# A change to a kernel

A Trainium2 kernel in raw Bass. Each change is traced through the code before it is run; then its result is given, and at the end why.

## The inputs

The reference program's inputs, by name, type and shape:

~~~text
x: float32 [16, 64, 128]
ctx_1024: float32 [16, 64, 128]
_lenS2: int32 [16]
mask_BxSxS2_ik0: int32 [16, 64, 64]
L0_xattn_wq: float32 [128, 128]
L0_xattn_bq: float32 [128]
L0_xattn_wk: float32 [128, 128]
L0_xattn_bk: float32 [128]
L0_xattn_wv: float32 [128, 128]
L0_xattn_bv: float32 [128]
L0_xattn_wo: float32 [128, 128]
L0_xattn_bo: float32 [128]
L0_ffn_router_w: float32 [4, 128, 4]
L0_ffn_router_b: float32 [4, 4]
L0_ffn_ln_g: float32 [4, 4, 128]
L0_ffn_ln_b: float32 [4, 4, 128]
L0_ffn_w1: float32 [4, 4, 128, 512]
L0_ffn_b1: float32 [4, 4, 512]
L0_ffn_w2: float32 [4, 4, 512, 128]
L0_ffn_b2: float32 [4, 4, 128]
L1_xattn_Wq: float32 [128, 128]
L1_xattn_bq: float32 [128]
L1_xattn_Wk: float32 [128, 128]
L1_xattn_bk: float32 [128]
L1_xattn_Wv: float32 [128, 128]
L1_xattn_bv: float32 [128]
L1_xattn_Wo: float32 [128, 128]
L1_xattn_bo: float32 [128]
L1_ffn_gate_w: float32 [128, 8]
L1_ffn_gate_b: float32 [8]
L1_ffn_w1: float32 [8, 128, 512]
L1_ffn_b1: float32 [8, 512]
L1_ffn_w2: float32 [8, 512, 128]
L1_ffn_b2: float32 [8, 128]
L2_xattn_wq: float32 [16, 8, 8]
L2_xattn_bq: float32 [16, 8]
L2_xattn_wk: float32 [16, 8, 8]
L2_xattn_bk: float32 [16, 8]
L2_xattn_wv: float32 [16, 8, 8]
L2_xattn_bv: float32 [16, 8]
L2_xattn_wo: float32 [128, 128]
L2_xattn_bo: float32 [128]
L2_ffn_Wr: float32 [128, 8]
L2_ffn_br: float32 [8]
L2_ffn_W1: float32 [8, 128, 512]
L2_ffn_b1: float32 [8, 512]
L2_ffn_W2: float32 [8, 512, 128]
L2_ffn_b2: float32 [8, 128]
L3_xattn_wq: float32 [128, 128]
L3_xattn_wk: float32 [128, 128]
L3_xattn_wv: float32 [128, 128]
L3_xattn_wo: float32 [128, 128]
L3_xattn_bo: float32 [128]
L3_ffn_Wq: float32 [128, 128]
L3_ffn_Wk: float32 [128, 128]
L3_ffn_Wv: float32 [128, 128]
L3_ffn_Wo: float32 [128, 128]
L3_ffn_g1: float32 [128]
L3_ffn_b1: float32 [128]
L3_ffn_g2: float32 [128]
L3_ffn_b2: float32 [128]
L3_ffn_Wg: float32 [128, 8]
L3_ffn_W1: float32 [8, 128, 64]
L3_ffn_W2: float32 [8, 64, 128]
~~~

## The kernel

This version passes the check below. Parts that the changes do not touch are left out, as marked.

~~~python
from contextlib import ExitStack
import concourse.bass as bass
from concourse import mybir
F32 = mybir.dt.float32
I32 = mybir.dt.int32
ALU = mybir.AluOpType
ACT = mybir.ActivationFunctionType
AX = mybir.AxisListType.X
P = 128
BATCH, SEQ = 16, 64
TILES = BATCH * SEQ // P
HEADS, HD = 16, 8
# ... lines 13 to 19 left out
LAYERS0, E0, E8 = 4, 4, 8
CACHE, SELF = 3, 4
# ... lines 22 to 24 left out
B1_L0, LNG_L0, LNB_L0, B1_L1 = 0, 64, 80, 96
B1_L2, BQ, BK, BV = 128, 160, 166, 172
# ... lines 27 to 32 stand in the diff
    with ExitStack() as ctx:
        def sb(name, shape, dt=F32):
            return ctx.enter_context(nc.sbuf_tensor(name, shape, dt))
        def sem(name):
            return ctx.enter_context(nc.semaphore(name))
        x = sb("x", [P, TILES, P])
        cur = sb("cur", [P, TILES, P])
        xh = sb("xh", [P, TILES, P])
        curT = sb("curT", [P, TILES * P])
        xhT = sb("xhT", [P, TILES * P])
# ... lines 43 to 47 left out
        ctxT = sb("ctxT", [P, TILES * P])
        keys_all = sb("keys_all", [P, 2, TILES * SEQ])
        cacheV = sb("cacheV", [SEQ, BATCH, P])
        nat = sb("nat", [P, 12, P])
        wat = sb("wat", [P, 20, P])
        rows8 = sb("rows8", [P, 3, HD])
        bt_rows = sb("bt_rows", [P, 2, P])
        bt = sb("bt", [P, 256])
        bcast = sb("bcast", [P, 4, P])
        bo = sb("bo", [1, 4, P])
        out_bias = sb("out_bias", [P, 4, P])
        bv_wide = sb("bv_wide", [P, 3, P])
# ... lines 60 to 66 left out
        ident = sb("ident", [P, P])
        ones = sb("ones", [P, P])
# ... lines 69 to 96 left out
        values_all = sb("values_all", [P, BATCH, HEADS // 2, 2 * (HD + 1)])
# ... lines 98 to 103 left out
        on = sb("on", [P, HEADS, HD])
        oT = sb("oT", [P, P])
        stat8 = sb("stat8", [P, TILES, 6])
        mv8 = sb("mv8", [P, TILES, 2])
        ve8 = sb("ve8", [P, TILES])
        rstd8 = sb("rstd8", [P, TILES])
# ... lines 110 to 120 left out
        ps = ctx.enter_context(nc.psum_tensor("ps", [P, 8, 512], F32))
        hid = [ps[:, c, :] for c in range(4)]
        bankA, bankB = ps[:, 6, :], ps[:, 7, :]
# ... lines 124 to 130 left out
        S = {n: sem(n) for n in names}
# ... lines 132 to 138 left out
        tile_values = bankA[:, 2 * P:4 * P]
        def pview(a, par):
            n, j, k = shape(a)
            return prob[par][:, 0:HEADS * k].rearrange("p (i j k) -> p i j k", i=n, k=k)
# ... lines 143 to 152 stand in the diff
                t = 2 * pair + 1
                body(t + 2, t + 1, t, t - 1, t + 3, 1)
                body(t + 3, t + 2, t + 1, t, t + 4, 0)
            for t in range(5, TILES + 1):
                at(t)
        def V(a, t):
            return TILES * a + t + 1
        def W(a, t, half=1):
            if a == CACHE:
                return TILES * a + 2 * t + half + 1
            return TILES * (a + (a > CACHE)) + t + 1
        def halves(a):
            return [(0, slice(0, 2)), (1, slice(2, 4))] if a == CACHE else [(1, slice(0, 2))]
        def wait(eng, name, value):
            if not isinstance(value, int) or value > 0:
                eng.wait_ge(S[name], value)
        @block.sync
        def _(sp):
            sp.dma_start(ctx_tok[:], A["ctx_1024"].rearrange("b s d -> (b s) d").rearrange("(t p) d -> p t d", p=P)).then_inc(S["in_ctx"], 16)
            for slot, n in enumerate(("wq", "wk", "wv", "wo")):
                sp.dma_start(nat[:, slot, :], A[f"L0_xattn_{n}"]).then_inc(S["in_w0"], 16)
# ... lines 174 to 219 left out
            dst = out.rearrange("b s d -> (b s) d").rearrange("(t p) d -> p t d", p=P)
# ... lines 221 to 225 left out
        def _(pool):
# ... lines 227 to 260 left out
            pool.memset(values_all[:], 0.0).then_inc(S["c_pool"], 1)
            pool.wait_ge(S["c_pool"], 12)
            pool.memset(values_all[0:SEQ, :, :, HD:HD + 1], 1.0).then_inc(S["c_pool"], 1)
            pool.memset(values_all[SEQ:P, :, :, 2 * HD + 1:2 * HD + 2], 1.0).then_inc(S["c_pool"], 1)
            pool.wait_ge(S["c_pool"], 14)
            pool.wait_ge(S["c_b_sb"], 1)
            pool.tensor_copy(bv_wide[:], bt[:, BV:BV + 3, None].broadcast_to([P, 3, P])).then_inc(S["c_bvw"], 1)
            pool.wait_ge(S["c_dve"], 1)
            def mult(o, a, b):
                return pool.tensor_tensor(o, a, b, ALU.mult)
            def power(v, s, e, n, name, val):
                pool.wait_ge(S[name + "mv"], val)
# ... lines 273 to 279 stand in the diff
                        if isinstance(f, int) and f == 0:
                            if a < CACHE:
                                pool.wait_ge(S["k_sb"], 2 * (a + 1))
                            if a < SELF:
                                pool.wait_ge(S["ob_sb"], a + 1)
                        kv, full = kview(a, par), [P, 2, HEADS // 2, SEQ]
                        hm = m8[:, None, :, None].broadcast_to(full)
                        if a <= CACHE:
                            old = keys_all[:, :, bass.ds(f * SEQ, SEQ)]
                            last = mult(kv[:, :, :, 0:SEQ], old[:, :, None, :].broadcast_to(full), hm)
                        if a < CACHE:
                            last.then_inc(S["a_kbd"], 1)
                        if a != SELF:
                            pool.wait_ge(S["a_xn"], V(a, f))
                            tile = x[:, bass.ds(f, 1), :]
                            pool.tensor_tensor(tile, tile, out_bias[:, a:a + 1, :], ALU.add).then_inc(S["a_bo"], 1)
                    if nn is not None:
                        o = 1 - par
                        power(mv[o][:, 1:2], rstd[o][:], ve[o][:], 1, "a_", V(a, nn))
                    if f is not None and a >= CACHE:
                        pool.wait_ge(S["a_qk_sb"], V(a, f))
                        k0 = SEQ if a == CACHE else 0
                        mult(kv[:, :, :, k0:k0 + SEQ], kT[par][:, :, None, :].broadcast_to(full), hm).then_inc(S["a_kbd"], 1)
                    if c is not None and a < CACHE:
                        wait(pool, "a_o", V(a, c) - 2)
                        pool.nop(nofuse=True)
                        pool.tensor_copy(vbd[par][:], values_all[:, bass.ds(c * 2, 2), :, :]).then_inc(S["a_vb"], 1)
                    if c is not None and a == CACHE:
                        wait(pool, "a_o", V(a, c) - 2)
                        pool.nop(nofuse=True)
# ... lines 310 to 319 stand in the diff
                     m16[:, :, None].broadcast_to([P, HEADS, HD])).then_inc(S["c_bd"], 1)
            def unit(l, h, last=False):
                v = 2 * l + h
                if h == 0:
# ... lines 324 to 326 left out
                    gb = bt[:, LNG_L0:LNB_L0 + 16].rearrange("p (w l e) -> p w l e", w=2, e=E0)
                    pool.tensor_copy(lay_gb[:], gb[:, :, bass.ds(l, 1), :].rearrange("p w o e -> p w (o e)")
                                     ).then_inc(S["lay_pool"], 1)
                    pool.wait_ge(S["lay_pool"], l + 1)
# ... lines 331 to 343 stand in the diff
            with pool.Fori(1, LAYERS0 - 1) as l:
                for h in range(2):
# ... lines 346 to 355 stand in the diff
                mult(keys_all[:, s], keys_all[:, s], past_k[:].rearrange("p t k -> p (t k)")).then_inc(S["c_cache"], 1)
# ... lines 357 to 366 stand in the diff
        def _(act):
            def copy(o, i):
                return act.activation(o, i, ACT.Copy)
            def ld(dst, src, s):
                act.dma_start(dst, src).then_inc(S[s], 16)
# ... lines 372 to 379 left out
            for g in range(2):
                act.wait_ge(S["c_cT"], g + 1)
                copy(ctxT[:, 512 * g:512 * g + 512], ps[:, 5 + g, :]).then_inc(S["c_c_sb"], 1)
# ... lines 383 to 391 stand in the diff
                    act.wait_ge(S["c_b_sb"], 1)
# ... lines 393 to 418 stand in the diff
                        act.wait_ge(S["a_xT"], V(a, f))
                        turned = bankA[:, 0:P].rearrange("p (b k) -> p b k", b=2)
                        if a == SELF:
                            copy(xnT[par][:], turned[:, :, None, :].broadcast_to([P, 2, 2, SEQ])).then_inc(S["a_xT_sb"], 1)
                        else:
                            copy(xnT[par][:, :, 0, :], turned).then_inc(S["a_xT_sb"], 1)
                    if c is not None:
                        for half, banks in halves(a):
                            act.wait_ge(S["a_sub"], W(a, c, half))
                            pv = pview(a, par)[:, banks]
                            act.activation(pv, pv, ACT.Exp, scale=SCALE).then_inc(S["a_exp"], 1)
                    if f is not None:
                        if a >= CACHE:
                            wait(act, "a_kbd", V(a, f) - 2)
                        act.wait_ge(S["a_qk"], V(a, f))
# ... lines 434 to 463 left out
                    def turned_out():
                        if p is not None:
                            act.wait_ge(S["a_oT"], V(a, p))
                            copy(oT[:], bankB[:, 256:384]).then_inc(S["a_oT_sb"], 1)
                    if a == CACHE:
                        turned_out()
                    if c is not None:
                        wait(act, "a_o", V(a, c) - 1)
                        turned_probs(0)
                    if a != CACHE:
                        turned_out()
# ... lines 475 to 487 stand in the diff
            def turned_gates(count, bank, e, half):
                act.wait_ge(S["g_cT"], count)
                copy(combT[0:e, 512 * half:512 * half + 512], ps[0:e, bank, :]).then_inc(S["g_cT_sb"], 1)
            def gates_T(m, e):
                for g in range(2):
                    turned_gates(2 * m - UNITS + g + 1, 6 + g, e, g)
            def hidden(step, parity, col, func, first=False):
                if not first:
                    wait(act, "e_y", step - 1)
                for c in range(CH):
                    act.wait_ge(S["e_h"], 4 * step + c + 1)
                    act.activation(hs[parity][:, c, :], hid[c], func, bias=lay_b1[:, col + c:col + c + 1]).then_inc(S["e_h_sb"], 1)
            def biases(col, n, count, used=None):
                if used is not None:
                    act.wait_ge(S["e_h_sb"], used)
# ... lines 503 to 512 stand in the diff
                    transposed(2 * u + 1, 6, curT[:, cols])
                    transposed(2 * u + 2, 7, xhT[:, cols])
                elif part == 1:
                    gates(u, E0, slice(HALF * h, HALF * h + HALF))
                else:
                    turned_gates(u + 1, 7, E0, h)
            def unit(l, h, last=False):
                v = 2 * l + h
                if h == 0:
                    biases(B1_L0 + 16 * l, 16, l + 1, None if isinstance(l, int) and l == 0 else CH * E0 * v)
                for e in range(E0):
# ... lines 524 to 530 stand in the diff
            with act.Fori(1, LAYERS0 - 1) as l:
                for h in range(2):
                    unit(l, h)
# ... lines 534 to 564 stand in the diff
            pe.wait_ge(S["in_ctx"], 16)
            for t in range(TILES):
                last = pe.transpose(ps[:, 5 + t // 4, (t % 4) * P:(t % 4 + 1) * P], ctx_tok[:, t, :], ident[:])
                if t % 4 == 3:
                    last.then_inc(S["c_cT"], 1)
            pe.wait_ge(S["in_w0"], 16 * 4)
            def weights(g):
# ... lines 572 to 605 stand in the diff
                if a < CACHE:
                    pe.wait_ge(S["v_sb"], 4 * a + 4)
                pe.wait_ge(S["ob_sb"], a + 1)
# ... lines 609 to 617 stand in the diff
                    wait(pe, "a_qk_sb", V(a, f) - 1)
                    if a >= CACHE:
                        wait(pe, "a_v", TILES * (a - CACHE) + f - 1)
                    pe.transpose(bankA[:, 0:P], xn[par][:], ident[:]).then_inc(S["a_xT"], 1)
# ... lines 622 to 628 left out
                def new_values(s, o):
                    for b in range(2):
                        dst = tile_values[:, b * P:(b + 1) * P]
# ... lines 632 to 637 left out
                def score(s, o, between=None):
# ... lines 639 to 643 left out
                    for i in range(n):
                        half, h0 = i * j // 8, i * j % 8
# ... lines 646 to 687 left out
                def body(f, s, c, p, nn, par):
# ... lines 689 to 694 left out
                    if f is not None:
                        pe.wait_ge(S["a_xT_sb"], V(a, f))
# ... lines 697 to 708 left out
                    if c is not None:
                        turn(c, par, range(1, GROUPS[a]))
                    if f is not None and a < SCORES_FIRST:
# ... lines 712 to 727 stand in the diff
                                     start=True, stop=True)
                last.then_inc(S["g_logits"], 1)
# ... lines 730 to 738 left out
            def gates_T(m, e):
                pe.wait_ge(S["g_comb"], m + 1)
                for g in range(2):
                    turn_gates(g, 6 + g, e)
                pe.wait_ge(S["g_cT_sb"], 2 * m - UNITS + 2)
# ... lines 744 to 748 left out
            def hidden(step, slot, loads, src, first=False):
                if loads is not None:
                    pe.wait_ge(S[f"in_w1_{slot}"], loads)
                for c in range(CH):
                    if not first:
                        wait(pe, "e_h_sb", 4 * step + c - 3)
                    pe.matmul(hid[c], lhsT=w1s[slot][:, c * P:(c + 1) * P], rhs=src, start=True, stop=True
                              ).then_inc(S["e_h"], 1)
            def outputs(step, parity, slot, loads, first=False):
                pe.wait_ge(S["e_h_sb"], 4 * step + 4)
                if loads is not None:
                    pe.wait_ge(S[f"in_w2_{slot}"], loads)
                if not first:
                    wait(pe, "e_acc", step - 1)
                for k in range(4):
                    for c in range(CH):
# ... lines 765 to 781 stand in the diff
                elif part == 1:
                    pe.wait_ge(S["n_T_sb"], 2 * u + 2)
                    router(curT, bass.ds(l * E0, E0), E0, range(HALF * h, HALF * h + HALF))
                else:
                    pe.wait_ge(S["g_comb"], u + 1)
                    turn_gates(h, 7, E0)
            def unit(l, h, last=False):
                v = 2 * l + h
                for e in range(E0):
# ... lines 791 to 796 left out
                    if e == 2 and not last:
                        lead(v + 1, l + h, 1 - h, 1)
                    if not (isinstance(v, int) and v == 0 and e == 0):
                        outputs(E0 * v + e - 1, (e - 1) % 2, (e - 1) % E0, 16 * (l + 1) if h == 0 and e > 0
# ... lines 801 to 808 stand in the diff
                for h in range(2):
                    unit(l, h)
            for h in range(2):
                unit(LAYERS0 - 1, h, last=(h == 1))
# ... lines 813 to 829 stand in the diff
                gated_bias(b2_l12[:, m - GATE_L1, :], E8)
# ... lines 831 to 858 stand in the diff
                    k = 4 * s + c
# ... lines 860 to 867 stand in the diff
                        last = pe.matmul(ps[:, 6 + s, k * P:(k + 1) * P], lhsT=hs[s][:, c, k * P:(k + 1) * P],
# ... lines 869 to 871 left out
        def _(dve):
            def link(ins, name, value):
                ins.then_inc(S[name], 1)
                dve.wait_ge(S[name], value)
            dve.wait_ge(S["c_id"], 3)
            dve.tensor_reduce(m8[:], m16[:].rearrange("p (i j) -> p j i", j=HEADS // 2), AX, ALU.add).then_inc(S["c_dve"], 1)
# ... lines 878 to 885 left out
            dve.tensor_tensor(past_k[:], iota_k[:, None, :].broadcast_to([P, TILES, SEQ]),
                              len_half[:, :, None].broadcast_to([P, TILES, SEQ]), ALU.is_lt).then_inc(S["c_past"], 1)
# ... lines 888 to 894 stand in the diff
                def stats(t, par):
                    link(dve.bn_stats(stat[par][:], src[:, bass.ds(t, 1), :].rearrange("p o d -> p (o d)")), "a_stat", V(a, t))
                    dve.nop(nofuse=True)
                    dve.bn_aggr(mv[par][:], stat[par][:]).then_inc(S["a_mv"], 1)
                def normal(t, par):
                    dve.wait_ge(S["a_mv"], V(a, t))
                    dve.wait_ge(S["a_rstd"], V(a, t))
                    wait(dve, "a_xT", V(a, t) - 2)
# ... lines 903 to 909 left out
                def maxima(s, par):
                    for half, banks in halves(a):
                        dve.wait_ge(S["a_s"], W(a, s, half))
# ... lines 913 to 942 left out
                def residual(p):
                    dve.wait_ge(S["a_y"], V(a, p))
                    if a != SELF:
                        dve.wait_ge(S["a_bo"], V(a, p))
                    tile = src[:, bass.ds(p, 1), :].rearrange("p o d -> p (o d)")
                    dve.tensor_tensor(tile, bankB[:, 384:512], tile, ALU.add).then_inc(S["a_res"], 1)
                def body(f, s, c, p, nn, par):
# ... lines 950 to 957 left out
                    if nn is not None:
                        normal(nn, 1 - par)
                    if s is not None and a != CACHE:
# ... lines 961 to 969 stand in the diff
                dve.nop(nofuse=True)
# ... lines 971 to 980 stand in the diff
                lg, two, key, sel, ex, cb = (v[:, tiles, 0:e] for v in (g_log, g_two, g_key, g_sel, g_exp, comb))
                most, tmp, total = (v[:, tiles] for v in (g_max, g_tmp, g_sum))
# ... lines 983 to 1012 left out
                else:
                    link(dve.memset(seen[:, 0, :], 0.0), "n_aff", 1)
                    for t in range(1, TILES):
                        link(dve.tensor_tensor(seen[:, t, :], seen[:, t - 1, :], g_sel[:, t - 1, :], ALU.add), "n_aff", t + 1)
                    dve.tensor_tensor(cb, ex, wide(total), ALU.mult).then_inc(S["g_rank"], 1)
# ... lines 1018 to 1022 left out
            def gated_sum(step, half, e, dst, parity=None, same=False):
                dve.wait_ge(S["e_y"], step + 1)
                wait(dve, "e_acc", step if same else step - 1)
                for k in range(HALF):
                    t = HALF * half + k
                    last = dve.scalar_tensor_tensor(out=dst[:, t, :],
                                                    in0=ps[:, 4 + (half if parity is None else parity), k * P:(k + 1) * P],
# ... lines 1030 to 1041 stand in the diff
                link(dve.tensor_reduce(g_tmp[:, tiles], comb[:, tiles, 0:E0], AX, ALU.add), "g_csum", u + 1)
            def unit(l, h, last=False):
# ... lines 1044 to 1046 left out
                for k in range(HALF):
                    t = HALF * h + k
                    ins = dve.scalar_tensor_tensor(out=cur[:, t, :], in0=cur[:, t, :], scalar=g_tmp[:, t:t + 1],
                                                   in1=ps[:, 6, k * P:(k + 1) * P], op0=ALU.mult, op1=ALU.add)
                link(ins, "g_init", v + 1)
                if not last:
                    unit_norm(v + 1, 1 - h)
                for e in range(E0):
# ... lines 1055 to 1061 stand in the diff
            with dve.Fori(1, LAYERS0 - 1) as l:
                for h in range(2):
                    unit(l, h)
            for h in range(2):
                unit(LAYERS0 - 1, h, last=(h == 1))
# ... lines 1067 to 1074 stand in the diff
                for g in range(2):
                    last = dve.tensor_tensor(x[:, 4 * g:4 * g + 4, :], ps[:, 6 + g, :].rearrange("p (t d) -> p t d", d=P),
                                             x[:, 4 * g:4 * g + 4, :], ALU.add)
                link(last, "g_init", m + 1)
                with dve.Fori(0, E8) as e:
# ... lines 1080 to 1095 stand in the diff
                    k = 4 * s + c
                    dve.wait_ge(S["l3_h_sb"], k + 1)
                    dve.wait_ge(S["l3_gate"], k + 1)
                    dve.tensor_tensor(hs[s][:, c, :], ps[:, 4 + k % 2, :], hs[s][:, c, :], ALU.mult).then_inc(S["l3_gated"], 1)
                dve.wait_ge(S["l3_res"], 1)
                dve.wait_ge(S["l3_y"], s + 1)
                dve.tensor_tensor(x[:, 4 * s:4 * s + 4, :], ps[:, 6 + s, :].rearrange("p (t d) -> p t d", d=P),
                                  x[:, 4 * s:4 * s + 4, :], ALU.add).then_inc(S["l3_x"], 1)
SMALL_LOADS = 18
WEIGHT_LOADS = 16
# ... lines 1106 to 1122 left out
~~~

## The check

Each version is built for the chip and then run in the instruction-level simulator with its race detector on. The run must end, and the outputs must be finite and agree with the reference within bounds. A version can fail by a data race, a semaphore race, a deadlock, NaN or inf, wrong values, a read of memory that it has not written, or a refusal by the build. The simulator fills memory that was never written with NaN and refuses most reads of bytes that still belong to an earlier tile.

## Change 1, to the kernel above

~~~diff
--- before.py
+++ after.py
@@ -27,6 +27,8 @@
 UNITS = 2 * LAYERS0
 HALF = TILES // 2
 GATE_L1, GATE_L2, GATE_L3 = UNITS, UNITS + 1, UNITS + 2
+NORM_A, NORM_U0, NORM_B, NORM_L1 = 0, 1, 2, UNITS + 2
+NORM_L2, NORM_MID, NORM_L3 = NORM_L1 + 2, NORM_L1 + 4, NORM_L1 + 6
 STEP_L1 = 2 * LAYERS0 * E0
 STEP_L2 = STEP_L1 + 2 * E8
 def build(nc, A, out):
@@ -143,10 +145,12 @@
         def kview(a, par):
             k = shape(a)[2]
             return kbd[par][:, 0:HEADS * k].rearrange("p (s j k) -> p s j k", s=2, k=k)
-        def attention_tiles(a, eng, body):
+        def attention_tiles(a, eng, body, extra=None):
             def at(t):
                 ok = [t + d if 0 <= t + d < TILES else None for d in (2, 1, 0, -1, 3)]
                 body(*ok, t % 2)
+                if extra is not None:
+                    extra(t)
             for t in range(-3, 1):
                 at(t)
             with eng.Fori(0, 2) as pair:
@@ -273,7 +277,7 @@
                 pool.tensor_tensor(e, v, epow[:, TILES:TILES + n], ALU.add).then_inc(S[name + "ve"], 1)
                 pool.wait_ge(S[name + "ve"], val)
                 pool.tensor_tensor(s, e, epow[:, 0:n], ALU.pow).then_inc(S[name + "rstd"], 1)
-            def attention(a):
+            def attention(a, extra):
                 def body(f, s, c, p, nn, par):
                     if f is not None:
                         wait(pool, "a_s", W(a, f) - (4 if a == CACHE else 2))
@@ -310,10 +314,13 @@
                         pool.tensor_copy(vca[par][0:SEQ, :, :, 0:HD],
                                          cacheV[:, bass.ds(c * 2, 2), :].rearrange("k b (h d) -> k b h d", d=HD)
                                          ).then_inc(S["a_vpast"], 1)
-                attention_tiles(a, pool, body)
-            def norm(k, tiles=slice(0, TILES)):
-                power(mv8[:, tiles, 1], rstd8[:, tiles], ve8[:, tiles], tiles.stop - tiles.start, "n_", k + 1)
-            attention(0)
+                attention_tiles(a, pool, body, extra)
+            def norm(k, h):
+                tiles = slice(HALF * h, HALF * h + HALF)
+                power(mv8[:, tiles, 1], rstd8[:, tiles], ve8[:, tiles], HALF, "n_", k + 1)
+            def at(steps):
+                return lambda t: norm(*steps[t]) if t in steps else None
+            attention(0, at({6: (NORM_A, 0), 8: (NORM_U0, 0)}))
             pool.wait_ge(S["in_wt"], 16 * WEIGHT_LOADS)
             for n in range(3):
                 mult(nat[:, 4 + n, :].rearrange("p (h d) -> p h d", d=HD), rows8[:, n:n + 1, :].broadcast_to([P, HEADS, HD]),
@@ -331,13 +338,12 @@
                 pool.wait_ge(S["n_T_sb"], 2 * v + 2)
                 for e in range(E0):
                     if e == 2 and not last:
-                        norm(v + 2, slice(HALF * (1 - h), HALF * (2 - h)))
+                        norm(v + 3, 1 - h)
                     wait(pool, "e_h", CH * (E0 * v + e - 1))
                     pool.nop(nofuse=True)
                     pool.tensor_scalar(xe[e % 2][:], xhT[:, 512 * h:512 * h + 512], lay_gb[:, 0, e:e + 1], lay_gb[:, 1, e:e + 1],
                                        ALU.mult, ALU.add).then_inc(S["e_xe"], 1)
-            norm(0)
-            norm(1, slice(0, HALF))
+            norm(NORM_B, 1)
             pool.wait_ge(S["c_b_sb"], 2)
             for h in range(2):
                 unit(0, h)
@@ -346,10 +352,10 @@
                     unit(l, h)
             for h in range(2):
                 unit(LAYERS0 - 1, h, last=(h == 1))
-            attention(1)
-            norm(GATE_L1 + 1)
-            attention(2)
-            norm(GATE_L2 + 1)
+            attention(1, at({6: (NORM_L1, 0)}))
+            norm(NORM_L1 + 1, 1)
+            attention(2, at({6: (NORM_L2, 0)}))
+            norm(NORM_L2 + 1, 1)
             pool.wait_ge(S["c_past"], 4)
             pool.wait_ge(S["k_sb"], 8)
             for s in range(2):
@@ -357,10 +363,9 @@
             pool.wait_ge(S["in_cv"], 16)
             mult(cacheV[:], cacheV[:], past_v[0:SEQ, :, None].broadcast_to([SEQ, BATCH, P])).then_inc(S["c_cache"], 1)
             pool.wait_ge(S["c_cache"], 3)
-            attention(CACHE)
-            norm(GATE_L3 + 1)
-            attention(SELF)
-            norm(GATE_L3 + 2)
+            attention(CACHE, at({6: (NORM_MID, 0)}))
+            attention(SELF, at({-2: (NORM_MID + 1, 1), 6: (NORM_L3, 0)}))
+            norm(NORM_L3 + 1, 1)
             pool.wait_ge(S["a_res"], TILES * 5)
             pool.tensor_tensor(x[:], x[:], cur[:], ALU.add).then_inc(S["l3_res"], 1)
         @block.scalar
@@ -383,9 +388,9 @@
             def weights(g):
                 act.wait_ge(S["c_wT"], g + 1)
                 slot = [0, 8, 12][g]
-                copy(wat[:, slot:slot + 4, :], (bankB if g else ps[:, 0, :]).rearrange("p (m n) -> p m n", n=P)
+                copy(wat[:, slot:slot + 4, :], ps[:, min(g, 1), :].rearrange("p (m n) -> p m n", n=P)
                      ).then_inc(S["c_w_sb"], 1)
-            def context(a):
+            def context_keys(a):
                 if a == 0:
                     act.wait_ge(S["c_bT"], 1)
                     copy(bt[:, P:2 * P], bankB[:, 0:P]).then_inc(S["c_b_sb"], 1)
@@ -393,26 +398,29 @@
                 act.wait_ge(S["k_ps"], a + 1)
                 for s in range(2):
                     if a == CACHE:
-                        copy(keys_all[:, s], ps[:, 4 + s, :]).then_inc(S["k_sb"], 1)
+                        copy(keys_all[:, s], ps[:, s, :]).then_inc(S["k_sb"], 1)
                     else:
-                        act.activation(keys_all[:, s], ps[:, 4 + s, :], ACT.Identity,
+                        act.activation(keys_all[:, s], ps[:, s, :], ACT.Identity,
                                        bias=bt[:, BK + 2 * a + s:BK + 2 * a + s + 1]).then_inc(S["k_sb"], 1)
-                if a < CACHE:
-                    for g in range(4):
-                        act.wait_ge(S["v_ps"], 4 * a + g + 1)
-                        for half in range(2):
-                            r = slice(64 * half, 64 * half + 64)
-                            v = ps[r, g, :].rearrange("p (b c g d) -> p b c g d", b=4, g=2, d=HD)[:, :, :, half, :]
-                            last = copy(values_all[r, 4 * g:4 * g + 4, :, (HD + 1) * half:(HD + 1) * half + HD], v)
-                        last.then_inc(S["v_sb"], 1)
+            def context_values(a, groups):
+                for g in groups if a < CACHE else ():
+                    act.wait_ge(S["v_ps"], 4 * a + g + 1)
+                    for half in range(2):
+                        r = slice(64 * half, 64 * half + 64)
+                        v = ps[r, 2 + g, :].rearrange("p (b c g d) -> p b c g d", b=4, g=2, d=HD)[:, :, :, half, :]
+                        last = copy(values_all[r, 4 * g:4 * g + 4, :, (HD + 1) * half:(HD + 1) * half + HD], v)
+                    last.then_inc(S["v_sb"], 1)
+            def context_bias(a):
                 act.wait_ge(S["ob_ps"], a + 1)
-                copy(out_bias[:, a, :], bankA[:, 0:P]).then_inc(S["ob_sb"], 1)
+                copy(out_bias[:, a, :], ps[:, 0, 0:P]).then_inc(S["ob_sb"], 1)
                 if a == 1:
-                    copy(bt[:, 0:P], bankA[:, P:2 * P]).then_inc(S["c_b_sb"], 1)
+                    copy(bt[:, 0:P], ps[:, 0, P:2 * P]).then_inc(S["c_b_sb"], 1)
             weights(0)
             act.wait_ge(S["c_pool"], 14)
-            context(0)
-            def attention(a):
+            context_keys(0)
+            context_values(0, range(4))
+            context_bias(0)
+            def attention(a, extra=None):
                 def body(f, s, c, p, nn, par):
                     if f is not None:
                         wait(act, "a_s", W(a, f) - (4 if a == CACHE else 2))
@@ -475,13 +483,21 @@
                     if c is not None:
                         for q in range(1, GROUPS[a]):
                             turned_probs(q)
-                attention_tiles(a, act, body)
+                attention_tiles(a, act, body, extra)
             def transposed(count, bank, dst):
                 act.wait_ge(S["n_T"], count)
                 copy(dst, ps[:, bank, :]).then_inc(S["n_T_sb"], 1)
-            def tokens_T(m):
-                for g in range(2):
-                    transposed(2 * m + g + 1, 6 + g, xhT[:, 512 * g:512 * g + 512])
+            def tokens_T(m, g):
+                transposed(2 * m + g + 1, 6 + g, xhT[:, 512 * g:512 * g + 512])
+            def next_context(a, m):
+                def extra(t):
+                    if t == 7:
+                        context_keys(a + 1)
+                    if t == 8:
+                        if m is not None:
+                            tokens_T(m, 0)
+                        context_values(a + 1, range(2))
+                return extra
             def gates(m, e, tiles=slice(0, TILES)):
                 act.wait_ge(S["g_sub"], m + 1)
                 act.activation(g_exp[:, tiles, 0:e], g_exp[:, tiles, 0:e], ACT.Exp).then_inc(S["g_ex"], 1)
@@ -503,10 +519,8 @@
                     act.nop(nofuse=True)
                 act.activation(lay_b1[:, 0:n], bt[:, bass.ds(col, n)], ACT.Copy).then_inc(S["lay_act"], 1)
                 act.wait_ge(S["lay_act"], count)
-            attention(0)
-            context(1)
-            weights(1)
-            act.wait_ge(S["c_b_sb"], 2)
+            attention(0, next_context(0, None))
+            context_values(1, range(2, 4))
             def lead(u, h, part):
                 cols = slice(512 * h, 512 * h + 512)
                 if part == 0:
@@ -524,7 +538,11 @@
                     hidden(E0 * v + e, e % 2, e * CH, ACT.Gelu)
                     if e > 0 and not last:
                         lead(v + 1, 1 - h, e - 1)
-            for part in range(3):
+            lead(0, 0, 0)
+            context_bias(1)
+            weights(1)
+            act.wait_ge(S["c_b_sb"], 2)
+            for part in range(1, 3):
                 lead(0, 0, part)
             for h in range(2):
                 unit(0, h)
@@ -534,31 +552,33 @@
             for h in range(2):
                 unit(LAYERS0 - 1, h, last=(h == 1))
             for a, m, base, table in ((1, GATE_L1, STEP_L1, B1_L1), (2, GATE_L2, STEP_L2, B1_L2)):
-                attention(a)
-                context(a + 1)
+                attention(a, next_context(a, m))
+                context_values(a + 1, range(2, 4))
+                context_bias(a + 1)
                 if a == 1:
                     weights(2)
-                tokens_T(m)
-                gates(m, E8)
+                tokens_T(m, 1)
                 laid = LAYERS0 + E8 * (m - GATE_L1) + 1
                 biases(table, CH, laid, CH * base)
                 hidden(base, 0, 0, ACT.Relu)
+                gates(m, E8)
+                hidden(base + 1, 1, 0, ACT.Relu)
                 gates_T(m, E8)
-                hidden(base + 1, 1, 0, ACT.Relu)
                 with act.Fori(1, E8) as e:
                     biases(table + CH * e, CH, laid + e, CH * (base + 2 * e))
                     for h in range(2):
                         hidden(base + 2 * e + h, h, 0, ACT.Relu)
-            attention(CACHE)
-            attention(SELF)
-            tokens_T(GATE_L3)
-            gates(GATE_L3, E8)
-            for s in range(2):
+            def relu(s):
                 for c in range(CH):
                     act.wait_ge(S["l3_h"], 4 * s + c + 1)
                     act.activation(hs[s][:, c, :], hid[c], ACT.Relu).then_inc(S["l3_h_sb"], 1)
-                if s == 0:
-                    gates_T(GATE_L3, E8)
+            attention(CACHE)
+            attention(SELF, lambda t: tokens_T(GATE_L3, 0) if t == 8 else None)
+            tokens_T(GATE_L3, 1)
+            relu(0)
+            gates(GATE_L3, E8)
+            relu(1)
+            gates_T(GATE_L3, E8)
         @block.tensor
         def _(pe):
             pe.wait_ge(S["c_id"], 3)
@@ -572,34 +592,36 @@
                 if g == 1:
                     pe.wait_ge(S["c_bd"], 3)
                 for m in range(4):
-                    last = pe.transpose((bankB if g else ps[:, 0, :])[:, m * P:(m + 1) * P], nat[:, 4 * g + m, :], ident[:])
+                    last = pe.transpose(ps[:, min(g, 1), m * P:(m + 1) * P], nat[:, 4 * g + m, :], ident[:])
                 last.then_inc(S["c_wT"], 1)
-            def context(a):
-                wk, wv, wo = (wat[:, 4 * a + n, :] for n in (1, 2, 3))
+            def context_keys(a):
+                wk = ident if a == CACHE else wat[:, 4 * a + 1, :]
                 if a == 0:
                     pe.wait_ge(S["in_tab"], 16 * 10)
                     pe.transpose(bankB[:, 0:P], bt_rows[:, 1, :], ident[:]).then_inc(S["c_bT"], 1)
-                if a == 1:
-                    pe.transpose(bankA[:, P:2 * P], bt_rows[:, 0, :], ident[:])
                 seqs = ctxT[:].rearrange("p (t b k) -> p b t k", b=2, k=SEQ)
                 for s in range(2):
                     for b in range(2):
-                        last = pe.matmul(ps[64 * b:64 * b + 64, 4 + s, :].rearrange("p (t k) -> p t k", k=SEQ),
-                                         lhsT=(ident if a == CACHE else wk)[:, 64 * s:64 * s + 64], rhs=seqs[:, b],
-                                         start=True, stop=True)
+                        last = pe.matmul(ps[64 * b:64 * b + 64, s, :].rearrange("p (t k) -> p t k", k=SEQ),
+                                         lhsT=wk[:, 64 * s:64 * s + 64], rhs=seqs[:, b], start=True, stop=True)
                 last.then_inc(S["k_ps"], 1)
+            def context_values(a, groups):
+                for g in groups if a < CACHE else ():
+                    for b in range(4 * g, 4 * g + 4):
+                        for half in range(2):
+                            last = pe.matmul(ps[64 * half:64 * half + 64, 2 + g, (b % 4) * P:(b % 4 + 1) * P],
+                                             lhsT=ctxT[:, SEQ * b:SEQ * b + SEQ], rhs=wat[:, 4 * a + 2, :], start=True, stop=True)
+                    last.then_inc(S["v_ps"], 1)
+            def context_bias(a):
+                pe.wait_ge(S["k_sb"], 2 * a + 2)
+                if a == 1:
+                    pe.transpose(ps[:, 0, P:2 * P], bt_rows[:, 0, :], ident[:])
+                if a == 0:
+                    pe.wait_ge(S["c_bvw"], 1)
+                    pe.wait_ge(S["in_bo"], 16 * 4)
                 if a < CACHE:
-                    for b in range(BATCH):
-                        for half in range(2):
-                            last = pe.matmul(ps[64 * half:64 * half + 64, b // 4, (b % 4) * P:(b % 4 + 1) * P],
-                                             lhsT=ctxT[:, SEQ * b:SEQ * b + SEQ], rhs=wv, start=True, stop=True)
-                        if b % 4 == 3:
-                            last.then_inc(S["v_ps"], 1)
-                    if a == 0:
-                        pe.wait_ge(S["c_bvw"], 1)
-                        pe.wait_ge(S["in_bo"], 16 * 4)
-                    pe.matmul(bankA[:, 0:P], lhsT=bv_wide[:, a, :], rhs=wo, start=True, stop=False)
-                pe.matmul(bankA[:, 0:P], lhsT=ones[0:1, :], rhs=bo[:, a, :], start=(a == CACHE), stop=True
+                    pe.matmul(ps[:, 0, 0:P], lhsT=bv_wide[:, a, :], rhs=wat[:, 4 * a + 3, :], start=True, stop=False)
+                pe.matmul(ps[:, 0, 0:P], lhsT=ones[0:1, :], rhs=bo[:, a, :], start=(a == CACHE), stop=True
                           ).then_inc(S["ob_ps"], 1)
             def context_read(a):
                 pe.wait_ge(S["k_sb"], 2 * a + 2)
@@ -609,9 +631,11 @@
             weights(0)
             pe.wait_ge(S["c_w_sb"], 1)
             pe.wait_ge(S["c_c_sb"], 2)
-            context(0)
+            context_keys(0)
+            context_values(0, range(4))
+            context_bias(0)
             context_read(0)
-            def attention(a):
+            def attention(a, extra):
                 wq, wk, wv, wo = (wat[:, 4 * a + n, :] for n in range(4))
                 def front_x(f, par):
                     pe.wait_ge(S["a_xn"], V(a, f))
@@ -712,16 +736,28 @@
                         score(f, par, p)
                     elif p is not None and (a != CACHE or c is None):
                         out_y(p)
-                attention_tiles(a, pe, body)
+                attention_tiles(a, pe, body, extra)
                 pe.wait_ge(S["a_res"], TILES * (a + 1))
             def turn_half(src, half, bank):
                 for k in range(HALF):
                     last = pe.transpose(ps[:, bank, k * P:(k + 1) * P], src[:, HALF * half + k, :], ident[:])
                 last.then_inc(S["n_T"], 1)
-            def turn_tokens(m):
-                for g in range(2):
-                    turn_half(xh, g, 6 + g)
-                pe.wait_ge(S["n_T_sb"], 2 * m + 2)
+            def turn_tokens(k, g):
+                pe.wait_ge(S["n_done"], k + 1)
+                turn_half(xh, g, 6 + g)
+            def next_context(a, k):
+                def extra(t):
+                    if t == 7:
+                        if a == 0:
+                            pe.wait_ge(S["in_wt"], 16 * WEIGHT_LOADS)
+                        pe.wait_ge(S["a_sub"], W(a, 6))
+                        context_keys(a + 1)
+                    if t == 8:
+                        pe.wait_ge(S["a_sub"], W(a, 7))
+                        if k is not None:
+                            turn_tokens(k, 0)
+                        context_values(a + 1, range(2))
+                return extra
             def router(srcT, cols, e, tiles=range(TILES)):
                 for k, t in enumerate(tiles):
                     last = pe.matmul(ps[:, 6, k * e:(k + 1) * e], lhsT=srcT[:, t * P:(t + 1) * P], rhs=rw[:, cols],
@@ -765,17 +801,11 @@
                         last = pe.matmul(ps[:, 4 + parity, k * P:(k + 1) * P], lhsT=hs[parity][:, c, k * P:(k + 1) * P],
                                          rhs=w2s[slot][:, c, :], start=(c == 0), stop=(c == CH - 1))
                 last.then_inc(S["e_y"], 1)
-            attention(0)
-            pe.wait_ge(S["in_wt"], 16 * WEIGHT_LOADS)
-            pe.wait_ge(S["in_bias"], 16 * SMALL_LOADS)
-            context(1)
-            weights(1)
-            context_read(1)
-            pe.wait_ge(S["c_b_sb"], 2)
-            pe.wait_ge(S["c_w_sb"], 2)
+            attention(0, next_context(0, None))
+            context_values(1, range(2, 4))
             def lead(u, l, h, part):
                 if part == 0:
-                    pe.wait_ge(S["n_done"], u + 2)
+                    pe.wait_ge(S["n_done"], NORM_U0 + 1 if isinstance(u, int) and u == 0 else u + 3)
                     wait(pe, "g_init", u)
                     turn_half(cur, h, 6)
                     turn_half(xh, h, 7)
@@ -801,8 +831,15 @@
                                 else 16 * l if h == 0 else 16 * (l + 1))
                     if e in (1, 3) and not last:
                         lead(v + 1, l + h, 1 - h, e - 1)
-            for part in range(3):
+            lead(0, 0, 0, 0)
+            pe.wait_ge(S["in_bias"], 16 * SMALL_LOADS)
+            context_bias(1)
+            weights(1)
+            for part in range(1, 3):
                 lead(0, 0, 0, part)
+            context_read(1)
+            pe.wait_ge(S["c_b_sb"], 2)
+            pe.wait_ge(S["c_w_sb"], 2)
             for h in range(2):
                 unit(0, h)
             with pe.Fori(1, LAYERS0 - 1) as l:
@@ -813,17 +850,20 @@
             outputs(STEP_L1 - 1, 1, E0 - 1, None)
             for a, m, base in ((1, GATE_L1, STEP_L1), (2, GATE_L2, STEP_L2)):
                 pe.wait_ge(S["e_acc"], base)
-                attention(a)
-                context(a + 1)
+                k = NORM_L1 + 2 * (m - GATE_L1)
+                attention(a, next_context(a, k))
+                context_values(a + 1, range(2, 4))
+                context_bias(a + 1)
                 if a == 1:
                     weights(2)
+                turn_tokens(k + 1, 1)
                 context_read(a + 1)
                 pe.wait_ge(S["c_w_sb"], 3)
-                pe.wait_ge(S["n_done"], m + 2)
-                turn_tokens(m)
+                pe.wait_ge(S["n_T_sb"], 2 * m + 2)
                 loaded = 16 * (LAYERS0 + E8 // 2 * (m - GATE_L1) + 1)
                 router(xhT, slice(16 + 8 * (m - GATE_L1), 24 + 8 * (m - GATE_L1)), E8)
                 hidden(base, 0, loaded, xhT[:, 0:512])
+                hidden(base + 1, 0, None, xhT[:, 512:1024])
                 if m == GATE_L1:
                     rank()
                 gates_T(m, E8)
@@ -831,28 +871,29 @@
                 def pair(e, final, base=base, loaded=loaded):
                     for k in range(4):
                         st = base + 2 * e
-                        h = (k + 1) % 2
-                        if not (final and k == 3):
-                            hidden(st + k + 1, (k + 1) // 2 % 2, None if h else loaded + 8 * (e + (2 if k == 3 else 0)),
+                        h = k % 2
+                        outputs(st + k, h, k // 2, None if h else loaded + 8 * e)
+                        if not (final and k >= 2):
+                            hidden(st + k + 2, (k // 2 + 1) % 2, None if h else loaded + 8 * (e + (2 if k >= 2 else 0)),
                                    xhT[:, 512 * h:512 * h + 512])
-                        outputs(st + k, k % 2, k // 2, None if k % 2 else loaded + 8 * e)
                 with pe.Fori(0, E8 // 2 - 1) as e:
                     pair(2 * e, False)
                 pair(E8 - 2, True)
                 pe.wait_ge(S["g_init"], m + 1)
             pe.wait_ge(S["e_acc"], STEP_L2 + 2 * E8)
-            attention(CACHE)
-            attention(SELF)
-            pe.wait_ge(S["n_done"], GATE_L3 + 3)
-            turn_tokens(GATE_L3)
+            attention(CACHE, None)
+            attention(SELF, lambda t: turn_tokens(NORM_L3, 0) if t == 8 else None)
+            turn_tokens(NORM_L3 + 1, 1)
+            pe.wait_ge(S["in_w2nd"], 32)
+            pe.wait_ge(S["n_T_sb"], 2 * GATE_L3 + 2)
             router(xhT, slice(32, 40), E8)
-            pe.wait_ge(S["in_w2nd"], 32)
             def hidden3(s):
                 for c in range(CH):
                     wait(pe, "l3_h_sb", 4 * s + c - 3)
                     pe.matmul(hid[c], lhsT=w1c[:].rearrange("p e f -> p (e f)")[:, c * P:(c + 1) * P],
                               rhs=xhT[:, 512 * s:512 * s + 512], start=True, stop=True).then_inc(S["l3_h"], 1)
             hidden3(0)
+            hidden3(1)
             gates_T(GATE_L3, E8)
             for s in range(2):
                 for c in range(CH):
@@ -860,8 +901,6 @@
                     wait(pe, "l3_gated", k - 1)
                     pe.matmul(ps[:, 4 + k % 2, :], lhsT=esel[:].rearrange("e g f -> e (g f)")[:, c * P:(c + 1) * P],
                               rhs=combT[:, 512 * s:512 * s + 512], start=True, stop=True).then_inc(S["l3_gate"], 1)
-                if s == 0:
-                    hidden3(1)
                 pe.wait_ge(S["l3_gated"], 4 * s + 4)
                 for k in range(4):
                     for c in range(CH):
@@ -888,7 +927,7 @@
             dve.tensor_tensor(past_v[:], iota_p[:, 0:1].broadcast_to([P, BATCH]), len_f[:], ALU.is_lt).then_inc(S["c_past"], 1)
             dve.tensor_scalar(kill_cache[:], iota_k[:], len_max[:, 0:1], None, ALU.is_ge).then_inc(S["c_past"], 1)
             dve.wait_ge(S["in_x"], 16)
-            def attention(a):
+            def attention(a, extra):
                 src = cur if a == SELF else x
                 if a == 1:
                     dve.wait_ge(S["in_mask"], 16)
@@ -961,9 +1000,10 @@
                         maxima(s, 1 - par)
                     if p is not None:
                         residual(p)
-                attention_tiles(a, dve, body)
+                attention_tiles(a, dve, body, extra)
                 dve.wait_ge(S["a_res"], TILES * (a + 1))
-            def norm(k, src, dst, tiles=range(TILES)):
+            def norm_stats(k, src, h):
+                tiles = range(HALF * h, HALF * h + HALF)
                 for t in tiles:
                     last = dve.bn_stats(stat8[:, t, :], src[:, t, :])
                 link(last, "n_stat", k + 1)
@@ -971,10 +1011,32 @@
                 for t in tiles:
                     last = dve.bn_aggr(mv8[:, t, :], stat8[:, t, :])
                 last.then_inc(S["n_mv"], 1)
+            def norm_apply(k, src, dst, h):
                 dve.wait_ge(S["n_rstd"], k + 1)
-                for t in tiles:
+                for t in range(HALF * h, HALF * h + HALF):
                     last = dve.tensor_scalar(dst[:, t, :], src[:, t, :], mv8[:, t, 0:1], rstd8[:, t:t + 1], ALU.subtract, ALU.mult)
                 return last
+            def drain_norm(a, k, src, dst, more=None):
+                def extra(t):
+                    if t == 6:
+                        dve.wait_ge(S["a_res"], V(a, HALF - 1))
+                        norm_stats(k, src, 0)
+                    if t == 7:
+                        if k < NORM_L3:
+                            norm_apply(k, src, dst, 0).then_inc(S["n_done"], 1)
+                        else:
+                            norm3(k, 0)
+                    if more is not None:
+                        more(t)
+                return extra
+            def norm3(k, h):
+                tiles = slice(HALF * h, HALF * h + HALF)
+                link(norm_apply(k, cur, xh, h), "n_aff", TILES + 2 + 2 * h)
+                for v, op in ((2, ALU.mult), (3, ALU.add)):
+                    last = dve.tensor_tensor(xh[:, tiles], xh[:, tiles], bcast[:, v:v + 1, :].broadcast_to([P, HALF, P]), op)
+                    if v == 2:
+                        link(last, "n_aff", TILES + 3 + 2 * h)
+                last.then_inc(S["n_done"], 1)
             def gate(m, e, bias, ranked=False, tiles=slice(0, TILES)):
                 count = tiles.stop - tiles.start
                 full = [P, count, e]
@@ -1030,12 +1092,19 @@
                                                     scalar=comb[:, t, bass.ds(e, 1)], in1=dst[:, t, :],
                                                     op0=ALU.mult, op1=ALU.add)
                 last.then_inc(S["e_acc"], 1)
-            attention(0)
+            def first_unit(t):
+                if t == 8:
+                    dve.wait_ge(S["n_done"], NORM_A + 1)
+                    norm_stats(NORM_U0, cur, 0)
+            attention(0, drain_norm(0, NORM_A, x, cur, first_unit))
+            norm_apply(NORM_U0, cur, xh, 0).then_inc(S["n_done"], 1)
+            norm_stats(NORM_B, x, 1)
+            norm_apply(NORM_B, x, cur, 1).then_inc(S["n_done"], 1)
+            dve.wait_ge(S["n_done"], NORM_B + 1)
             dve.wait_ge(S["in_bias"], 16 * SMALL_LOADS)
-            norm(0, x, cur).then_inc(S["n_done"], 1)
-            dve.wait_ge(S["n_done"], 1)
             def unit_norm(u, h):
-                norm(u + 1, cur, xh, range(HALF * h, HALF * h + HALF)).then_inc(S["n_done"], 1)
+                norm_stats(u + 2, cur, h)
+                norm_apply(u + 2, cur, xh, h).then_inc(S["n_done"], 1)
             def unit_gate(u, l, h):
                 tiles = slice(HALF * h, HALF * h + HALF)
                 gate(u, E0, rbias[:, None, bass.ds(l * E0, E0)], tiles=tiles)
@@ -1055,7 +1124,6 @@
                     gated_sum(E0 * v + e, h, e, cur, parity=e % 2, same=True)
                     if e == 0 and not last:
                         unit_gate(v + 1, l + h, 1 - h)
-            unit_norm(0, 0)
             unit_gate(0, 0, 0)
             for h in range(2):
                 unit(0, h)
@@ -1067,8 +1135,10 @@
             dve.wait_ge(S["e_acc"], STEP_L1)
             link(dve.tensor_tensor(x[:], x[:], cur[:], ALU.add), "l0_x", 1)
             for a, m, base in ((1, GATE_L1, STEP_L1), (2, GATE_L2, STEP_L2)):
-                attention(a)
-                norm(m + 1, x, xh).then_inc(S["n_done"], 1)
+                k = NORM_L1 + 2 * (m - GATE_L1)
+                attention(a, drain_norm(a, k, x, xh))
+                norm_stats(k + 1, x, 1)
+                norm_apply(k + 1, x, xh, 1).then_inc(S["n_done"], 1)
                 c0 = 16 + 8 * (m - GATE_L1)
                 gate(m, E8, rbias[:, None, c0:c0 + 8], ranked=(m == GATE_L1))
                 dve.wait_ge(S["g_b2"], m + 1)
@@ -1080,16 +1150,16 @@
                     for h in range(2):
                         gated_sum(base + 2 * e + h, h, e, x)
                 dve.wait_ge(S["e_acc"], base + 2 * E8)
-            attention(CACHE)
-            norm(GATE_L3 + 1, x, cur).then_inc(S["n_done"], 1)
-            dve.wait_ge(S["n_done"], GATE_L3 + 2)
-            attention(SELF)
-            link(norm(GATE_L3 + 2, cur, xh), "n_aff", TILES + 2)
-            for v, op in ((2, ALU.mult), (3, ALU.add)):
-                last = dve.tensor_tensor(xh[:], xh[:], bcast[:, v:v + 1, :].broadcast_to([P, TILES, P]), op)
-                if v == 2:
-                    link(last, "n_aff", TILES + 3)
-            last.then_inc(S["n_done"], 1)
+            attention(CACHE, drain_norm(CACHE, NORM_MID, x, cur))
+            dve.wait_ge(S["n_done"], NORM_MID + 1)
+            def second_half(t):
+                if t == -2:
+                    norm_stats(NORM_MID + 1, x, 1)
+                    norm_apply(NORM_MID + 1, x, cur, 1).then_inc(S["n_done"], 1)
+                    dve.wait_ge(S["n_done"], NORM_MID + 2)
+            attention(SELF, drain_norm(SELF, NORM_L3, cur, xh, second_half))
+            norm_stats(NORM_L3 + 1, cur, 1)
+            norm3(NORM_L3 + 1, 1)
             gate(GATE_L3, E8, None)
             for s in range(2):
                 for c in range(CH):
~~~

### Trace

1. Hunks in order.
 - Constants: norm indices NORM_A..NORM_L3.
 - `attention_tiles`: an `extra(t)` hook after the body.
 - Pool: `norm(k, h)` on half tiles, called from hooks; unit norm becomes `v + 3`.
 - ACT: `context` split into keys (banks 0,1), values (banks 2-5) and bias (bank 0); weights in bank 0 or 1; `next_context` hooks; gates moved around `hidden`; `relu(s)` for the last layer.
 - PE: the same split; `turn_tokens(k, g)` to banks 6 and 7; `lead(0,...)` before `context_bias(1)`; `hidden` two steps ahead in `pair`; `hidden3(1)` earlier.
 - DVE: `norm_stats`/`norm_apply`, `drain_norm`, `norm3`, `second_half`. Touched: stat8, mv8, ve8, rstd8, cur, xh, n_stat/n_mv/n_rstd/n_done/n_aff.

2. Which t reach the hook? `range(-3, 1)` and `range(5, TILES + 1)` run `at`; the Fori bodies for t=1..4 call `body` only. The hooks use -2, 6, 7 and 8, so each is met exactly once.

3. Norm counts. UNITS=8, so A=0, U0=1, B=2, unit u=1..7 is `u + 2` = 3..9, L1=10,11, L2=12,13, MID=14,15, L3=16,17. DVE program order is A (t=6), U0 (t=8), B, units, L1, L2, MID, L3; Pool's calls are in that order, with `norm(v + 3, 1 - h)` equal to DVE's `unit_norm(v + 1, 1 - h)`. PE waits `NORM_U0 + 1` = 2 for u=0 and `u + 3` = 4..10 otherwise; DVE's n_done for unit u is u+3. Counts agree.

4. Can stat8, mv8 or rstd8 be overwritten early? A and U0 both use half 0. Before U0's stats, `dve.wait_ge(S["n_done"], NORM_A + 1)` waits for A's apply, the last reader of mv8 and rstd8. The wait also makes the new cur visible to `bn_stats`; the Trainium skill's Vector page says that program order alone does not make such a read safe. Later norms on a half follow the n_rstd wait of a norm on the other half, except unit 1, which follows B on half 1 and is covered by `dve.wait_ge(S["n_done"], NORM_B + 1)`. Closed.

5. Does the Pool block at t=6 starve anyone? Pool waits n_mv after its t=6 body. DVE reaches `norm_stats` after maxima(7) and residual(5); those need kbd(7) (Pool t=5) and earlier vbd copies. vbd(7), at Pool t=7, is not among the visible needs. DVE's wait `V(a, HALF - 1)` is tile 3, already issued. No cycle.

6. SELF at t=-2. Pool first does `power` for nn=1, then waits a_qk_sb for f=0, then norm 15. DVE has done normal(0) at t=-3 and normal(1) at t=-2 before `second_half`, so a_qk of tile 0 does not need DVE's blocked part. cur tiles 4..7 are first an nn at t=1, after `wait_ge(S["n_done"], NORM_MID + 2)` = 16. Tiles 0..3 are covered by the wait for 15 before SELF. x half 1 is stable: CACHE ended on a_res 32, and Pool's x += cur waits a_res 40. Closed.

7. Banks 0,1 at PE t=7 while attention runs. `pe.wait_ge(S["a_sub"], W(a, 6))` = 8a+7 frees tile 6's scores; t=8 waits `W(a, 7)` before banks 2,3. `halves(a)` gives two banks per tile outside CACHE, so tile 6 (even) in 0,1 and tile 7 (odd) in 2,3 fits. The bank lines of `score` are left out; the parity mapping is not printed. `a_sub` follows both DVE reads of the tile. Banks 4,5 wait until after `a_res`.

8. keys_all rewritten by ACT at t=7: is Pool still reading? Pool's last `mult` for f=7 is at t=5. PE has consumed kbd(7) in its scores before its t=7 hook, and ACT waits `k_ps`, incremented after that. Ordered. values_all batches 0..7 are rewritten at t=8, after `act.wait_ge(S["a_oT"], V(a, p))` for p=7, which follows vbd(7) through PE and DVE. Batches 8..15 come later still. Next attention: Pool waits `ob_sb` and ACT still issues the bias copy after the values. PE's `context_read` waits v_sb, and Pool's first vbd sits behind a_s counts from scores issued after it.

9. Bank 6 at t=8 with `turn_half(xh, 0, 6)`. The t=8 body ends with out_y(7), which needs oT of tile 7, so xT, new values and any o of tile 7 are consumed. The y that DVE may still read is `bankB[:, 384:512]`, bank 7. Half 1 goes to bank 7 only after `a_res`. xh half 0 is covered by `n_done`, k+1. The Trainium skill's PSUM page makes two engines in one bank and quadrant an error; here the banks differ.

10. `context_keys(1)` inputs. wat slot 5 is not produced by `weights` (slots 0, 8, 12), so it comes by DMA, and `in_wt` is waited in the t=7 hook. Could SP hold those loads behind attention 0? The SP lines are left out; no printed line suggests it. BK columns of bt come from a=0. `context_bias(1)` needs bt_rows, and `in_bias` is waited just before it. It also waits `k_sb` 4, so keys in banks 0 and 1 are read before bias (bank 0) and weights(1) (bank 1).

11. Startup: weights(0) in bank 0 is followed by `c_w_sb` 1, and ctx transposes in banks 5,6 by `c_c_sb` 2. ACT does keys, values, bias; PE's bias waits only `k_sb` 2 and loads. Before unit 0, PE waits `context_read(1)`, `c_b_sb` 2 and `c_w_sb` 2, so banks 0..5 are free. ACT and PE both run lead part 0, bias, weights, parts 1-2. DVE's B needs Pool's norm(2), which precedes Pool's unit, stands behind the load wait and the c_bd work, and waits n_mv, which DVE raises before it waits n_rstd. No cycle.

12. L1/L2 experts. n_T: units give 16, then 17/18, 19/20, 21/22; `tokens_T(m, g)` waits 2m+g+1 with m=8..10, matching. PE hidden(base+1) waits `4*step + c - 3` = 4·base+c+1, i.e. ACT's chunk c of base; ACT runs that before `gates`. ACT hidden(base+1) needs e_y ≥ base, already met. rank and gates_T on PE come after both hiddens, and ACT's gates wait on DVE, fed by the router issued earlier.

13. `pair`, e=0: outputs(base), hidden(base+2, slot 1, loaded+0); outputs(base+1), hidden(base+3); outputs(base+2), hidden(base+4, slot 0, loaded+16); outputs(base+3), hidden(base+5). Removed code waited the same values for base+2 and base+4. ACT hidden(s) waits e_y ≥ s-1, outputs already issued; PE hidden(s+2) waits ACT's step s+1. Last pair, e=6: k=0,1 give base+14 and base+15, then none: 16 steps. The reload waits are left out, but hidden is only issued earlier relative to the outputs that could gate a reload.

14. Layer 3. `norm3` n_aff: 10,11 for h=0 and 12,13 for h=1; the removed code used 10,11, so the base holds. xh is multiplied then added with a link between. hidden3(1) waits l3_h_sb c+1 from relu(0), before gates on ACT; relu(1) writes hs[1], idle since L2. PE's gates_T follows both; ACT matches.

15. Weighing. Waits, counts and buffer ages agree throughout. The riskiest access is PE writing keys into banks 0,1 while tile 7 is in flight; `pe.wait_ge(S["a_sub"], W(a, 6))` closes it, provided that scores lie by parity. Unseen SP gating is the other residue. No fault stands; the forecast is a pass.

Verdict before the run: it passes the check (chance of passing: 82 in 100).

### Result

The version passed the check.

## Why change 1 passed

A near version failed with a data race:

~~~text
RaceCondition: Single-core race (core 0)
READ(wat) without proper synchronization with prior op WRITE(wat) that updates in_wt to 176, but this READ only waited on in_wt >= 0. The prior op is SDMA packets on HWDGE queue of SP (qSPDynamicHW) engines 0,1,2,3,4,5,6,7,8,9,10,11,12,13,14,15 (#36 on engine 0).
Prior Instruction I-89 :  SP DMACopy out=[dt.float32@wat_set+640:[[2560, 128], [1, 128]]] in=[dt.float32@in_L1_xattn_Wk_dram_set:[[128, 128], [1, 128]]] queue=qSPDynamicHW mode=Copy oob_is_err=True cce_op=AluOpType.bypass single_packet=False ant_dge_precooked=True  update:S[in_wt]+=16
[cut]
~~~

From that version to this one:

~~~diff
--- before.py
+++ after.py
@@ -749,4 +749,6 @@
                 def extra(t):
                     if t == 7:
+                        if a == 0:
+                            pe.wait_ge(S["in_wt"], 16 * WEIGHT_LOADS)
                         pe.wait_ge(S["a_sub"], W(a, 6))
                         context_keys(a + 1)
~~~

The place most easily broken is the move of `context_keys(a + 1)` from after `attention(0)` into the t = 7 hook. Its `wk` is `wat[:, 4 * a + 1, :]`, slot 5 for a = 1. `weights` writes `wat` slots 0-3, 8-11 and 12-15, so slot 5 comes by DMA. In the old code `pe.wait_ge(S["in_wt"], 16 * WEIGHT_LOADS)` after `attention(0)` stood in front of the read. This diff removes that line and puts the same wait, under `if a == 0:`, in front of the moved call.

The near version lacks exactly that wait. Its message names DMA I-89 writing `wat_set+640`, and 640 / 128 is slot 5. It raises `in_wt` to 176, the 11th load, while the read waited on `in_wt >= 0`. The reader's own line is cut; it is likely the key matmul on PE. With the wait PE needs 16 × 16 = 256, which covers all 16 loads, slot 6 for the values included.

The deciding rule comes from the message: a read must be synchronized with the completed DMA that wrote its bytes, here by a wait on PE for that DMA's increment. The Trainium skill's DMA page agrees: data has landed only at the full count.

The score banks are kept by the `a_sub` waits for tiles 6 and 7. The simulator pass does not prove the chip.

The trace in hindsight. The forecast was right. Step 10 decided it: slot 5 comes by DMA, and "`in_wt` is waited in the t=7 hook". Step 15 ranked the PSUM banks as the riskiest access instead, though the near run failed on `wat`; the needed line had been checked all the same.

Two details are false, and neither changes the verdict. Step 11 says that PE's bias waits only `k_sb` 2 and loads, but `context_bias(0)` also has `pe.wait_ge(S["c_bvw"], 1)`, which a Pool copy raises after `c_b_sb` 1; ACT raises that in `context_keys(0)`, so no cycle follows. Step 13 says that `hidden` is issued earlier relative to the outputs, but inside the experts the order on PE is as before: in both versions `hidden(s + 2)` stands between `outputs(s)` and `outputs(s + 1)`. What moves is `hidden(base + 1)`, now ahead of `rank` and `gates_T`. The norm counts, `n_T` 17 to 22, the `pair` trips and `n_aff` 10 to 13 recount correctly.

Step 7 (score banks by parity, the place of `a_sub`), step 9 (bank 6 contents) and step 10 (SP order) rested on left-out lines. In the simulator the result settles them: no race was raised, and SP's loads are not held back until after attention 0 in a way that deadlocks.

To carry over. When a block that reads DMA-loaded weights moves ahead of the point where its engine waited for the load, check that the full-count wait on that semaphore moves with it, on the same engine and before the first read, or that another wait of that engine before the read already follows the load's full count through a chain of waits.
